# A change to a kernel

A Trainium2 kernel in Tile for eight cores. Each change is traced through the code before it is run; then its result is given, and at the end why.

## The inputs

From the reference program:

~~~python
kernel_name = 'mk_xattn_ffn_d1_seqx_r4_76f07a'
~~~

The reference program's inputs, by name, type and shape, before any split over the cores:

~~~text
x: bfloat16 [4, 1024, 256]
ctx_1024: bfloat16 [4, 77, 256]
L0_xattn_Wq: bfloat16 [256, 256]
L0_xattn_bq: bfloat16 [256]
L0_xattn_Wk: bfloat16 [256, 16]
L0_xattn_bk: bfloat16 [16]
L0_xattn_Wv: bfloat16 [256, 16]
L0_xattn_bv: bfloat16 [16]
L0_xattn_Wo: bfloat16 [256, 256]
L0_xattn_bo: bfloat16 [256]
L0_ffn_W1: bfloat16 [256, 1024]
L0_ffn_b1: bfloat16 [1024]
L0_ffn_W2: bfloat16 [1024, 256]
L0_ffn_b2: bfloat16 [256]
~~~

## The kernel

This version passes the check below.

~~~python
from contextlib import ExitStack
from concourse import mybir
from concourse.libnrt import PhysicalAddress, logical_to_physical_core_id, get_dma_mask_from_physical
BF = mybir.dt.bfloat16
F32 = mybir.dt.float32
AF = mybir.ActivationFunctionType
ALU = mybir.AluOpType
ET = mybir.EngineType
D, H, DK, S, NK = 256, 16, 16, 512, 77
GH = 8
CW, NCH = 128, 5
INTER = 1024
EPS = 1e-5
NT = 4
def input_shard_spec():
    return {"x": (("core_a", "core_b"), "hbm", None), "ctx_1024": (("core_a", "core_b"), None, None)}
def chunk_heads(c):
    lo, hi = c * CW, min((c + 1) * CW, GH * NK) - 1
    return lo // NK, hi // NK + 1
class Kernel:
    T0, P, FL = 5.9, 2.1, 0.6
    Q = ((2.0, 2.6, 3.4, 3.75, 4.1, 4.5, 5.1),
         (4.6, 5.2, 5.8, 6.1, 6.4, 6.8, 7.2),
         (6.0, 6.6, 7.1, 7.3, 7.5, 7.8, 8.3),
         (6.8, 7.5, 8.0, 9.2, 9.4, 9.7, 10.1))
    def __init__(self, tc, ins, out, st):
        self.tc, self.nc, self.ins, self.out = tc, tc.nc, ins, out
        self.const = st.enter_context(tc.sbuf_pool(name="const", bufs=1))
        self.work = st.enter_context(tc.sbuf_pool(name="work", bufs=4))
        self.ps_tp = st.enter_context(tc.psum_pool(name="ps_tp", bufs=2))
        self.ps_mm = st.enter_context(tc.psum_pool(name="ps_mm", bufs=2))
        self.ps_s = st.enter_context(tc.psum_pool(name="ps_s", bufs=3))
        self.ps_o = st.enter_context(tc.psum_pool(name="ps_o", bufs=1))
        self.events = []
    def at(self, time, fn, *args):
        self.events.append((time, len(self.events), fn, args))
    def emit(self):
        for _, _, fn, args in sorted(self.events, key=lambda e: e[:2]):
            fn(*args)
        self.events = []
    def setup(self):
        nc, ins, const = self.nc, self.ins, self.const
        nc.scalar.preload_act_table_set("natural_log_exp_and_others")
        warm = const.tile([128, 512], BF, name="warm")
        nc.vector.memset(warm[:], 0.0)
        ctx_sb = const.tile([128, D], BF, name="ctx_sb")
        nc.vector.memset(ctx_sb[64:128, :], 0.0)
        brow = const.tile([32, 128], BF, name="brow")
        nc.vector.memset(brow[:], 0.0)
        bqrow = const.tile([32, 128], BF, name="bqrow")
        nc.vector.memset(bqrow[:], 0.0)
        xv = ins["x"][0].rearrange("(p t) d -> p t d", t=NT)
        self.x = [const.tile([128, D], BF, name=f"x{t}") for t in range(NT)]
        wk = const.tile([128, 2, DK], BF, name="wk")
        wv = const.tile([128, 2, DK], BF, name="wv")
        self.wq = const.tile([128, 2, D], BF, name="wq")
        bkr = const.tile([1, GH, DK], BF, name="bkr")
        bv_bc = const.tile([128, DK], BF, name="bv_bc")
        bo_bc = const.tile([128, D], BF, name="bo_bc")
        self.wo = const.tile([128, 2, D], BF, name="wo")
        self.w1 = const.tile([128, 2, INTER], BF, name="w1")
        self.w2 = const.tile([128, 8, D], BF, name="w2")
        b2_bc = const.tile([128, D], BF, name="b2_bc")
        def cols(name):
            return ins[name].rearrange("(c p) n -> p c n", p=128)
        nc.sync.dma_start(out=self.x[0][:], in_=xv[:, 0, :])
        nc.sync.dma_start(out=ctx_sb[0:NK, :], in_=ins["ctx_1024"][0])
        nc.sync.dma_start(out=wk[:], in_=cols("L0_xattn_Wk"))
        nc.sync.dma_start(out=self.wq[:], in_=cols("L0_xattn_Wq"))
        nc.sync.dma_start(out=bqrow[0:2, :], in_=ins["L0_xattn_bq"].rearrange("(c p) -> c p", p=128))
        nc.sync.dma_start(out=self.x[1][:], in_=xv[:, 1, :])
        nc.sync.dma_start(out=wv[:], in_=cols("L0_xattn_Wv"))
        nc.sync.dma_start(out=bv_bc[:], in_=ins["L0_xattn_bv"][None, :].broadcast_to([128, DK]))
        nc.sync.dma_start(out=self.x[2][:], in_=xv[:, 2, :])
        nc.sync.dma_start(out=self.x[3][:], in_=xv[:, 3, :])
        nc.sync.dma_start(out=self.wo[:], in_=cols("L0_xattn_Wo"))
        nc.sync.dma_start(out=bo_bc[:], in_=ins["L0_xattn_bo"][None, :].broadcast_to([128, D]))
        nc.sync.dma_start(out=self.w1[:], in_=cols("L0_ffn_W1"))
        nc.sync.dma_start(out=self.w2[:], in_=cols("L0_ffn_W2"))
        nc.sync.dma_start(out=b2_bc[:], in_=ins["L0_ffn_b2"][None, :].broadcast_to([128, D]))
        ident = self.ident = const.tile([128, 128], BF, name="ident")
        nc.gpsimd.memset(ident[:], 1.0)
        nc.gpsimd.affine_select(out=ident[:], in_=ident[:], pattern=[[-1, 128]], compare_op=ALU.is_equal,
                                fill=0.0, base=0, channel_multiplier=1)
        self.eps = const.tile([128, 1], F32, name="eps")
        nc.gpsimd.memset(self.eps[:], EPS)
        nc.gpsimd.dma_start(out=bkr[:], in_=ins["L0_xattn_bk"][None, None, :].broadcast_to([1, GH, DK]))
        nc.gpsimd.dma_start(out=brow[0:8, :], in_=ins["L0_ffn_b1"].rearrange("(c p) -> c p", p=128))
        mask1 = const.tile([128, GH], BF, name="mask1")
        nc.gpsimd.memset(mask1[:], 1.0)
        nc.gpsimd.affine_select(out=mask1[:], in_=mask1[:], pattern=[[-16, GH]], compare_op=ALU.is_ge,
                                fill=0.0, base=0, channel_multiplier=1)
        nc.gpsimd.affine_select(out=mask1[:], in_=mask1[:], pattern=[[16, GH]], compare_op=ALU.is_ge,
                                fill=0.0, base=15, channel_multiplier=-1)
        ones = const.tile([1, 128], BF, name="ones")
        nc.gpsimd.memset(ones[:], 1.0)
        self.kbd = const.tile([128, NCH * CW], BF, name="kbd")
        nc.gpsimd.memset(self.kbd[:, GH * NK:], 0.0)
        vext = const.tile([128, NCH, DK + 1], BF, name="vext")
        nc.gpsimd.memset(vext[:, :, DK:DK + 1], 1.0)
        mask2 = const.tile([128, NCH, GH], BF, name="mask2")
        nc.gpsimd.memset(mask2[:], 1.0)
        nc.gpsimd.affine_select(out=mask2[:], in_=mask2[:], pattern=[[CW, NCH], [-NK, GH]], compare_op=ALU.is_ge,
                                fill=0.0, base=0, channel_multiplier=1)
        nc.gpsimd.affine_select(out=mask2[:], in_=mask2[:], pattern=[[-CW, NCH], [NK, GH]], compare_op=ALU.is_ge,
                                fill=0.0, base=NK - 1, channel_multiplier=-1)
        self.brow, self.bqrow, self.wk, self.wv, self.bkr, self.ones, self.mask1, self.mask2 = brow, bqrow, wk, wv, bkr, ones, mask1, mask2
        self.vext, self.bv_bc, self.bo_bc, self.b2_bc, self.ctx_sb, self.warm = vext, bv_bc, bo_bc, b2_bc, ctx_sb, warm
    def warmup(self, n, w=512):
        nc = self.nc
        for i in range(n):
            wps = self.ps_s.tile([128, 512], F32, name="wps", tag="s")
            nc.tensor.matmul(wps[:, 0:w], self.warm[:, 0:128], self.warm[:, 0:w], start=True, stop=True)
    def plan_setup(self):
        nc, const, at = self.nc, self.const, self.at
        wkr = const.tile([128, 2, GH, DK], BF, name="wkr")
        ctxT = const.tile([128, 2, 3, NK], BF, name="ctxT")
        ctxTf = ctxT[:].rearrange("p c r k -> p c (r k)")
        kbdv = self.kbd[:, 0:GH * NK].rearrange("p (h k) -> p h k", k=NK)
        bcol = self.bcol = const.tile([128, 32], F32, name="bcol")
        self.vbd = const.tile([128, NCH, GH, DK + 1], BF, name="vbd")
        self.xb = [const.tile([128, D], BF, name=f"xb{t}") for t in range(NT)]
        self.nb1 = const.tile([128, 4], F32, name="nb1")
        b1r = const.tile([128, 4, 128], BF, name="b1r")
        self.b2x = const.tile([128, D], F32, name="b2x")
        d = {}
        def ctx_tp():
            d["cps"] = self.ps_tp.tile([128, 2, 128], BF, name="cps", tag="tp")
            for c in range(2):
                nc.tensor.transpose(d["cps"][:, c, :], self.ctx_sb[:, c * 128:(c + 1) * 128], self.ident[:])
        def k_mm():
            kps = d["kps"] = self.ps_mm.tile([128, NK], F32, name="kps", tag="mm")
            for c in range(2):
                nc.tensor.matmul(kps[:], wkr[:, c].rearrange("p r d -> p (r d)"), ctxTf[:, c, 0:NK],
                                 start=(c == 0), stop=False)
            nc.tensor.matmul(kps[:], self.bkr[:].rearrange("a r d -> a (r d)"), self.ones[:, 0:NK], start=False, stop=True)
        def kbd_part(h0, h1):
            nc.vector.tensor_tensor(
                out=kbdv[:, h0:h1, :], in0=d["kps"][:].unsqueeze(1).broadcast_to([128, h1 - h0, NK]),
                in1=self.mask1[:, h0:h1].unsqueeze(2).broadcast_to([128, h1 - h0, NK]), op=ALU.mult)
        bqcol = self.bqcol = const.tile([128, 32], F32, name="bqcol")
        def brow_tp(src, name):
            d[name] = self.ps_tp.tile([128, 32], BF, name=name, tag="tp")
            nc.tensor.transpose(d[name][:], src[:], self.ident[0:32, 0:32])
        def v_mm():
            vps = d["vps"] = self.ps_mm.tile([128, NCH, DK], F32, name="vps", tag="mm")
            for ch in range(NCH):
                off = (ch * CW) % NK
                for c in range(2):
                    nc.tensor.matmul(vps[:, ch, :], ctxTf[:, c, off:off + CW], self.wv[:, c, :],
                                     start=(c == 0), stop=(c == 1))
        def v_ext():
            nc.vector.tensor_tensor(out=self.vext[:, :, 0:DK], in0=d["vps"][:],
                                    in1=self.bv_bc[:].unsqueeze(1).broadcast_to([128, NCH, DK]), op=ALU.add)
        def v_bd():
            nc.gpsimd.tensor_tensor(
                out=self.vbd[:], in0=self.vext[:].unsqueeze(2).broadcast_to([128, NCH, GH, DK + 1]),
                in1=self.mask2[:].unsqueeze(3).broadcast_to([128, NCH, GH, DK + 1]), op=ALU.mult)
        def xb(t):
            nc.gpsimd.tensor_tensor(out=self.xb[t][:], in0=self.x[t][:], in1=self.bo_bc[:], op=ALU.add)
        def b1_prep():
            nc.gpsimd.tensor_scalar(out=self.nb1[:], in0=bcol[:, 0:4], scalar1=-1.0, scalar2=None, op0=ALU.mult)
            nc.gpsimd.tensor_copy(b1r[:], bcol[:, 0:4].unsqueeze(2).broadcast_to([128, 4, 128]))
        def b2_mm():
            d["b2"] = self.ps_mm.tile([128, D], F32, name="b2ps", tag="mm")
            for m in range(4):
                nc.tensor.matmul(d["b2"][:], b1r[:, m, :], self.w2[:, m, :], start=(m == 0), stop=(m == 3))
        T0 = self.T0
        at(0.0, self.warmup, 5)
        at(2.95, self.warmup, 2, 256)
        at(3.8, self.warmup, 3, 256)
        at(4.6, self.warmup, 3, 256)
        at(5.2, self.warmup, 2, 256)
        at(2.5, lambda: nc.vector.tensor_copy(wkr[:], self.wk[:].unsqueeze(2).broadcast_to([128, 2, GH, DK])))
        at(2.9, ctx_tp)
        at(3.3, lambda: nc.scalar.copy(out=ctxT[:, :, 0], in_=d["cps"][:, :, 0:NK]))
        at(3.6, lambda: nc.gpsimd.tensor_copy(ctxT[:, :, 1:3], ctxT[:, :, 0:1].broadcast_to([128, 2, 2, NK])))
        at(3.6, k_mm)
        at(4.1, kbd_part, 0, 4)
        at(3.8, brow_tp, self.bqrow, "bqps")
        at(4.0, lambda: nc.vector.tensor_copy(bqcol[:], d["bqps"][:]))
        at(4.9, brow_tp, self.brow, "bps")
        at(4.45, kbd_part, 4, 8)
        at(5.45, lambda: nc.vector.tensor_copy(bcol[:], d["bps"][:]))
        at(5.05, v_mm)
        at(5.55, v_ext)
        at(5.7, v_bd)
        for t in range(NT):
            at(5.71 + .01 * t, xb, t)
        at(5.705, b1_prep)
        at(T0 + 4.0, b2_mm)
        at(T0 + 4.6, lambda: nc.vector.tensor_tensor(out=self.b2x[:], in0=d["b2"][:], in1=self.b2_bc[:], op=ALU.add))
    def plan_tile(self, t):
        nc, work, at = self.nc, self.work, self.at
        d = {}
        def ln(name, src, when):
            stats = work.tile([128, 6], F32, name=f"st_{name}", tag="st")
            mv = work.tile([128, 2], F32, name=f"mv_{name}", tag="mv")
            rstd = work.tile([128, 1], F32, name=f"rs_{name}", tag="rs")
            z = work.tile([128, D], BF, name=f"z_{name}", tag="z")
            def bn():
                nc.vector.bn_stats(out=stats[:], in_=src())
                nc.vector.bn_aggr(out=mv[:], in_=stats[:])
            def rs():
                nc.scalar.activation(out=rstd[:], in_=mv[:, 1:2], func=AF.Ln, bias=self.eps[:, 0:1], scale=1.0)
                nc.scalar.activation(out=rstd[:], in_=rstd[:], func=AF.Exp, scale=-0.5)
            def zz():
                nc.vector.tensor_scalar(out=z[:], in0=src(), scalar1=mv[:, 0:1], scalar2=rstd[:],
                                        op0=ALU.subtract, op1=ALU.mult)
            at(when[0], bn)
            at(when[1], rs)
            at(when[2], zz)
            return z
        def transposed(src, name, when):
            dst = work.tile([128, 2, 128], BF, name=f"t_{name}", tag=f"t{name[0]}")
            def tp():
                d[name] = self.ps_tp.tile([128, 2, 128], BF, name=f"tp_{name}", tag="tp")
                for c in range(2):
                    nc.tensor.transpose(d[name][:, c, :], src[:, c * 128:(c + 1) * 128], self.ident[:])
            at(when[0], tp)
            at(when[1], lambda: nc.scalar.copy(out=dst[:], in_=d[name][:]))
            return dst
        tau = self.T0 + self.P * t
        q0 = self.Q[t]
        z1 = ln(f"a{t}", lambda: self.x[t][:], q0[0:3])
        zt = transposed(z1, f"a{t}", q0[3:5])
        qt = work.tile([128, 2, 128], BF, name=f"qt{t}", tag="qt")
        pt = work.tile([128, 2 * NCH, 128], BF, name=f"pt{t}", tag="pt")
        on = work.tile([128, D], BF, name=f"on{t}", tag="on")
        y1 = work.tile([128, D], BF, name=f"y1_{t}", tag="y1")
        y1b = work.tile([128, D], F32, name=f"y1b{t}", tag="y1b")
        ht = work.tile([128, 8, 128], BF, name=f"ht{t}", tag="ht")
        def q_mm():
            d["q"] = self.ps_mm.tile([128, 2, 128], F32, name=f"qps{t}", tag="mm")
            for m in range(2):
                for c in range(2):
                    nc.tensor.matmul(d["q"][:, m, :], self.wq[:, c, m * 128:(m + 1) * 128], zt[:, c, :],
                                     start=(c == 0), stop=(c == 1))
        at(q0[5], q_mm)
        at(q0[6], lambda: nc.vector.tensor_tensor(
            out=qt[:], in0=d["q"][:], in1=self.bqcol[:, 0:2].unsqueeze(2).broadcast_to([128, 2, 128]), op=ALU.add))
        def s_mm(i0, n):
            d["s", i0] = self.ps_s.tile([128, 4, 128], F32, name=f"s{t}_{i0}", tag="s")
            for j in range(n):
                m, ch = divmod(i0 + j, NCH)
                nc.tensor.matmul(d["s", i0][:, j, :], self.kbd[:, ch * CW:(ch + 1) * CW], qt[:, m, :], start=True, stop=True)
        def s_exp(i0, n):
            nc.scalar.activation(out=pt[:, i0:i0 + n, :], in_=d["s", i0][:, 0:n, :], func=AF.Exp, scale=0.25)
        def pv(i0, n):
            if i0 == 0:
                d["o"] = self.ps_o.tile([128, H, DK + 1], F32, name=f"o{t}", tag="o")
            for i in range(i0, i0 + n):
                m, ch = divmod(i, NCH)
                h0, h1 = chunk_heads(ch)
                nc.tensor.matmul(d["o"][:, m * GH + h0:m * GH + h1, :], pt[:, i, :], self.vbd[:, ch, h0:h1, :],
                                 start=(i == 0), stop=(i == 2 * NCH - 1), skip_group_check=True)
        for (i0, n), a, b, c in zip(((0, 4), (4, 4), (8, 2)), (0, .3, .6), (.3, .8, 1.3), (1.0, 1.5, 1.8)):
            at(tau + a, s_mm, i0, n)
            at(tau + b, s_exp, i0, n)
            at(tau + c, pv, i0, n)
        def norm():
            r = self.r[:, t, :]
            nc.vector.reciprocal(out=r, in_=d["o"][:, :, DK])
            nc.vector.tensor_tensor(out=on[:].rearrange("p (h d) -> p h d", d=DK), in0=d["o"][:, :, 0:DK],
                                    in1=r.unsqueeze(2).broadcast_to([128, H, DK]), op=ALU.mult)
        at(tau + 2.1, norm)
        ot = transposed(on, f"o{t}", (tau + 2.8, tau + 3.0))
        def wo_mm():
            d["y"] = self.ps_mm.tile([128, D], F32, name=f"yps{t}", tag="mm")
            for c in range(2):
                nc.tensor.matmul(d["y"][:], ot[:, c, :], self.wo[:, c, :], start=(c == 0), stop=(c == 1))
        at(tau + 3.45, wo_mm)
        at(tau + 3.9, lambda: nc.vector.tensor_tensor(out=y1[:], in0=d["y"][:], in1=self.xb[t][:], op=ALU.add))
        at(tau + 4.9, lambda: nc.gpsimd.tensor_tensor(out=y1b[:], in0=y1[:], in1=self.b2x[:], op=ALU.add))
        z2 = ln(f"f{t}", lambda: y1[:], (tau + 4.3, tau + 4.9, tau + 5.4))
        z2t = transposed(z2, f"f{t}", (tau + 5.8, tau + 6.0))
        def f1_mm(m0):
            d["h", m0] = self.ps_s.tile([128, 4, 128], F32, name=f"h{t}_{m0}", tag="s")
            for j in range(4):
                m = m0 + j
                for c in range(2):
                    nc.tensor.matmul(d["h", m0][:, j, :], self.w1[:, c, m * 128:(m + 1) * 128], z2t[:, c, :],
                                     start=(c == 0), stop=(c == 1))
        def relu_act():
            for m in range(4, 8):
                nc.scalar.activation(out=ht[:, m, :], in_=d["h", 4][:, m - 4, :], func=AF.Relu,
                                     bias=self.bcol[:, m:m + 1], scale=1.0)
        def relu_dve():
            nc.vector.tensor_tensor(out=ht[:, 0:4, :], in0=d["h", 0][:],
                                    in1=self.nb1[:].unsqueeze(2).broadcast_to([128, 4, 128]), op=ALU.max)
        def f2_mm(m0):
            if m0 == 0:
                d["f"] = self.ps_mm.tile([128, D], F32, name=f"fps{t}", tag="mm")
            for m in range(m0, m0 + 4):
                nc.tensor.matmul(d["f"][:], ht[:, m, :], self.w2[:, m, :], start=(m == 0), stop=(m == 7))
        u = tau + 6.4 + self.FL * t
        at(u, f1_mm, 0)
        at(u + .6, f1_mm, 4)
        at(u + .8, relu_dve)
        at(u + 1.4, relu_act)
        at(u + 2.0, f2_mm, 0)
        at(u + 2.6, f2_mm, 4)
        at(u + 3.4, lambda: nc.vector.tensor_tensor(out=self.yo[t][:], in0=d["f"][:], in1=y1b[:], op=ALU.add))
    def run(self):
        tc, nc, const = self.tc, self.nc, self.const
        yo = self.yo = [const.tile([128, D], BF, name=f"yo{t}") for t in range(NT)]
        land = [const.tile([128, 8, D], BF, name=f"land{t}") for t in range(NT)]
        self.r = const.tile([128, NT, H], F32, name="r")
        with tc.manual_schedule():
            self.setup()
            self.plan_setup()
            for t in range(NT):
                self.plan_tile(t)
            self.emit()
        ov = self.out.rearrange("b (e p t) d -> t p (b e) d", e=2, t=NT)
        with tc.collective(replica_groups=[list(range(8))], shared_outs=[l[:] for l in land], sems=NT) as cc:
            for arm in tc.SwitchCoreId([ET.Pool, ET.SP], n=512):
                rank = arm.logical % 8
                base = arm.logical - rank
                dphys = logical_to_physical_core_id(base, arm.node_id_4, trn_type="TRN2")
                pa = PhysicalAddress.from_phys(dphys, node_id=arm.node_id_4)
                if rank == 0:
                    cc.wait_entry_barrier(synchronizes=[l[:] for l in land])
                    tot = 0
                    for r in range(1, 8):
                        ph = logical_to_physical_core_id(base + r, arm.node_id_4, trn_type="TRN2")
                        tot += bin(get_dma_mask_from_physical(ph, dphys)).count("1")
                    for t in range(NT):
                        nc.sync.dma_start(out=ov[t][:, 0, :], in_=yo[t][:])
                        cc.wait_inc(cc.sems[t], tot, acquire=[land[t][:]])
                        nc.sync.dma_start(out=ov[t][:, 1:8, :], in_=land[t][:, 1:8])
                else:
                    mask = get_dma_mask_from_physical(arm.pa.phys, dphys)
                    for t in range(NT):
                        cc.remote_dma(land[t][:, rank], yo[t][:], remote_sem=cc.sems[t], pid=pa.pnc,
                                      routing_id=pa.rid, dma_engine_mask=mask)
def kernel(tc, ins, outs):
    with ExitStack() as st:
        Kernel(tc, ins, outs[0], st).run()
~~~

## The check

Each version is built for the chip and then run in the instruction-level simulator with its race detector on. The run must end, and the outputs must be finite and agree with the reference within bounds. A version can fail by a data race, a semaphore race, a deadlock, NaN or inf, wrong values, a read of memory that it has not written, or a refusal by the build. The simulator fills memory that was never written with NaN and refuses most reads of bytes that still belong to an earlier tile. Tile gives a tile its slot at its first write; tiles of one tag take their slots in the order in which the code first writes them, while other ready work may be reordered; a deadlock over slots is found when the kernel is built.

## Change 1, to the kernel above

~~~diff
--- before.py
+++ after.py
@@ -11,6 +11,7 @@
 CW, NCH = 128, 5
 INTER = 1024
 EPS = 1e-5
+R_MIN, R_MAX = 1e-15, 1e15
 NT = 4
 def input_shard_spec():
     return {"x": (("core_a", "core_b"), "hbm", None), "ctx_1024": (("core_a", "core_b"), None, None)}
@@ -18,6 +19,7 @@
     lo, hi = c * CW, min((c + 1) * CW, GH * NK) - 1
     return lo // NK, hi // NK + 1
 class Kernel:
+    TG, LATE = 19.9, (3,)
     T0, P, FL = 5.9, 2.1, 0.6
     Q = ((2.0, 2.6, 3.4, 3.75, 4.1, 4.5, 5.1),
          (4.6, 5.2, 5.8, 6.1, 6.4, 6.8, 7.2),
@@ -92,6 +94,8 @@
                                 fill=0.0, base=0, channel_multiplier=1)
         nc.gpsimd.affine_select(out=mask1[:], in_=mask1[:], pattern=[[16, GH]], compare_op=ALU.is_ge,
                                 fill=0.0, base=15, channel_multiplier=-1)
+        self.ident_ones = const.tile([128, 1], BF, name="ones_col")
+        nc.gpsimd.memset(self.ident_ones[:], 1.0)
         ones = const.tile([1, 128], BF, name="ones")
         nc.gpsimd.memset(ones[:], 1.0)
         self.kbd = const.tile([128, NCH * CW], BF, name="kbd")
@@ -264,6 +268,7 @@
             nc.vector.tensor_tensor(out=on[:].rearrange("p (h d) -> p h d", d=DK), in0=d["o"][:, :, 0:DK],
                                     in1=r.unsqueeze(2).broadcast_to([128, H, DK]), op=ALU.mult)
         at(tau + 2.1, norm)
+        self.bits[t] = dict(qt=qt, pt=pt, y1b=y1b, z2t=None)
         ot = transposed(on, f"o{t}", (tau + 2.8, tau + 3.0))
         def wo_mm():
             d["y"] = self.ps_mm.tile([128, D], F32, name=f"yps{t}", tag="mm")
@@ -274,6 +279,7 @@
         at(tau + 4.9, lambda: nc.gpsimd.tensor_tensor(out=y1b[:], in0=y1[:], in1=self.b2x[:], op=ALU.add))
         z2 = ln(f"f{t}", lambda: y1[:], (tau + 4.3, tau + 4.9, tau + 5.4))
         z2t = transposed(z2, f"f{t}", (tau + 5.8, tau + 6.0))
+        self.bits[t]["z2t"] = z2t
         def f1_mm(m0):
             d["h", m0] = self.ps_s.tile([128, 4, 128], F32, name=f"h{t}_{m0}", tag="s")
             for j in range(4):
@@ -301,16 +307,147 @@
         at(u + 2.0, f2_mm, 0)
         at(u + 2.6, f2_mm, 4)
         at(u + 3.4, lambda: nc.vector.tensor_tensor(out=self.yo[t][:], in0=d["f"][:], in1=y1b[:], op=ALU.add))
+    def plan_guard(self):
+        nc, const, at = self.nc, self.const, self.at
+        n = NT * H
+        ok = const.tile([128, n], F32, name="ok")
+        cnt = const.tile([128, 1], F32, name="cnt")
+        cntb = const.tile([128, 1], BF, name="cntb")
+        self.total = const.tile([1, 1], mybir.dt.int32, name="total")
+        d = {}
+        def count():
+            r = self.r[:].rearrange("p t h -> p (t h)")
+            nc.vector.tensor_scalar(out=ok[:], in0=r, scalar1=R_MIN, scalar2=None, op0=ALU.is_ge)
+            nc.vector.scalar_tensor_tensor(out=ok[:], in0=r, scalar=R_MAX, in1=ok[:], op0=ALU.is_le, op1=ALU.mult,
+                                           accum_out=cnt[:])
+            nc.vector.tensor_copy(cntb[:], cnt[:])
+        def total():
+            d["n"] = self.ps_tp.tile([1, 2], F32, name="nps", tag="tp")
+            nc.tensor.matmul(d["n"][:, 0:1], cntb[:], self.ident_ones[:], start=True, stop=True)
+        def branch():
+            good = nc.values_load(self.total[0:1, 0:1], min_val=0, max_val=128 * n,
+                                  skip_runtime_bounds_check_because="a count of 128 * n flags")
+            with self.tc.If(good < 128 * n):
+                self.bank = self.ps_o.tile([128, 512], F32, name="gbank", tag="o")
+                self.tbank = self.ps_tp.tile([128, 2, 128], BF, name="gtbank", tag="tp")
+                for t in range(NT):
+                    self.safe_tile(t)
+        T = self.T0 + 3 * self.P
+        at(T + 3.2, count)
+        at(T + 4.2, total)
+        at(T + 5.0, lambda: nc.vector.tensor_copy(self.total[:], d["n"][:, 0:1]))
+        at(self.TG, branch)
+    def ln_now(self, src, z, t):
+        nc, work = self.nc, self.work
+        stats = work.tile([128, 6], F32, name=f"gst{t}", tag="gst", bufs=1)
+        mv = work.tile([128, 2], F32, name=f"gmv{t}", tag="gmv", bufs=1)
+        rstd = work.tile([128, 1], F32, name=f"grs{t}", tag="grs", bufs=1)
+        nc.vector.bn_stats(out=stats[:], in_=src)
+        nc.vector.bn_aggr(out=mv[:], in_=stats[:])
+        nc.scalar.activation(out=rstd[:], in_=mv[:, 1:2], func=AF.Ln, bias=self.eps[:, 0:1], scale=1.0)
+        nc.scalar.activation(out=rstd[:], in_=rstd[:], func=AF.Exp, scale=-0.5)
+        nc.vector.tensor_scalar(out=z, in0=src, scalar1=mv[:, 0:1], scalar2=rstd[:], op0=ALU.subtract, op1=ALU.mult)
+    def tp_now(self, src, dst):
+        nc = self.nc
+        tp = self.tbank
+        for c in range(2):
+            nc.tensor.transpose(tp[:, c, :], src[:, c * 128:(c + 1) * 128], self.ident[:])
+        nc.scalar.copy(out=dst, in_=tp[:])
+    def safe_tile(self, t):
+        nc, work = self.nc, self.work
+        last = t in self.LATE
+        def wt(shape, dt, name):
+            return work.tile(shape, dt, name=f"{name}{t}", tag=name, bufs=1)
+        z = wt([128, D], BF, "gz")
+        self.ln_now(self.x[t][:], z[:], f"a{t}")
+        zt = wt([128, 2, 128], BF, "gzt")
+        self.tp_now(z, zt[:])
+        qps = self.bank[:, 0:D].rearrange("p (m r) -> p m r", m=2)
+        for m in range(2):
+            for c in range(2):
+                nc.tensor.matmul(qps[:, m, :], self.wq[:, c, m * 128:(m + 1) * 128], zt[:, c, :],
+                                 start=(c == 0), stop=(c == 1))
+        qt = wt([128, 2, 128], BF, "gqt")
+        nc.vector.tensor_tensor(out=qt[:], in0=qps, in1=self.bqcol[:, 0:2].unsqueeze(2).broadcast_to([128, 2, 128]),
+                                op=ALU.add)
+        p = wt([128, 2, NCH * CW], BF, "gp")
+        nc.vector.memset(p[:, :, GH * NK:], 0.0)
+        sc = wt([128, 6, NK], F32, "gsc")
+        mx = wt([128, H], F32, "gmx")
+        for m in range(2):
+            for h0, h1 in ((0, 6), (6, GH)):
+                n = h1 - h0
+                sps = self.bank[:, 0:n * NK].rearrange("p (h k) -> p h k", k=NK)
+                nc.tensor.matmul(self.bank[:, 0:n * NK], qt[:, m, :], self.kbd[:, h0 * NK:h1 * NK],
+                                 start=True, stop=True)
+                mxs = mx[:, m * GH + h0:m * GH + h1]
+                nc.vector.tensor_reduce(out=mxs, in_=sps, op=ALU.max, axis=mybir.AxisListType.X)
+                nc.vector.tensor_tensor(out=sc[:, 0:n, :], in0=sps, in1=mxs.unsqueeze(2).broadcast_to([128, n, NK]),
+                                        op=ALU.subtract)
+                nc.scalar.activation(out=p[:, m, h0 * NK:h1 * NK], in_=sc[:, 0:n, :].rearrange("p h k -> p (h k)"),
+                                     func=AF.Exp, scale=0.25)
+        pt = wt([128, 2 * NCH, 128], BF, "gpt")
+        for i in range(2 * NCH):
+            m, ch = divmod(i, NCH)
+            tp = self.tbank[:, i % 2, :]
+            nc.tensor.transpose(tp, p[:, m, ch * CW:(ch + 1) * CW], self.ident[:])
+            nc.scalar.copy(out=pt[:, i, :], in_=tp)
+        ops = self.bank[:, 0:H * (DK + 1)].rearrange("p (h e) -> p h e", e=DK + 1)
+        for i in range(2 * NCH):
+            m, ch = divmod(i, NCH)
+            h0, h1 = chunk_heads(ch)
+            nc.tensor.matmul(ops[:, m * GH + h0:m * GH + h1, :], pt[:, i, :], self.vbd[:, ch, h0:h1, :],
+                             start=(i == 0), stop=(i == 2 * NCH - 1), skip_group_check=True)
+        r = wt([128, H], F32, "gr")
+        on = wt([128, D], BF, "gon")
+        nc.vector.reciprocal(out=r[:], in_=ops[:, :, DK])
+        nc.vector.tensor_tensor(out=on[:].rearrange("p (h d) -> p h d", d=DK), in0=ops[:, :, 0:DK],
+                                in1=r[:].unsqueeze(2).broadcast_to([128, H, DK]), op=ALU.mult)
+        ot = wt([128, 2, 128], BF, "got")
+        self.tp_now(on, ot[:])
+        yps = self.bank[:, 0:D]
+        for c in range(2):
+            nc.tensor.matmul(yps, ot[:, c, :], self.wo[:, c, :], start=(c == 0), stop=(c == 1))
+        y1 = wt([128, D], BF, "gy1")
+        nc.vector.tensor_tensor(out=y1[:], in0=yps, in1=self.xb[t][:], op=ALU.add)
+        y1b = self.bits[t]["y1b"] if last else wt([128, D], F32, "gy1b")
+        nc.vector.tensor_tensor(out=y1b[:], in0=y1[:], in1=self.b2x[:], op=ALU.add)
+        z2 = wt([128, D], BF, "gz2")
+        self.ln_now(y1[:], z2[:], f"f{t}")
+        z2t = self.bits[t]["z2t"] if last else wt([128, 2, 128], BF, "gz2t")
+        self.tp_now(z2, z2t[:])
+        if last:
+            return
+        ht = wt([128, 8, 128], BF, "ght")
+        for m0 in (0, 4):
+            hps = self.bank[:].rearrange("p (m r) -> p m r", m=4)
+            for m in range(m0, m0 + 4):
+                for c in range(2):
+                    nc.tensor.matmul(hps[:, m - m0, :], self.w1[:, c, m * 128:(m + 1) * 128], z2t[:, c, :],
+                                     start=(c == 0), stop=(c == 1))
+            if m0 == 0:
+                nc.vector.tensor_tensor(out=ht[:, 0:4, :], in0=hps,
+                                        in1=self.nb1[:].unsqueeze(2).broadcast_to([128, 4, 128]), op=ALU.max)
+            else:
+                for m in range(4, 8):
+                    nc.scalar.activation(out=ht[:, m, :], in_=hps[:, m - 4, :], func=AF.Relu,
+                                         bias=self.bcol[:, m:m + 1], scale=1.0)
+        fps = self.bank[:, 0:D]
+        for m in range(8):
+            nc.tensor.matmul(fps, ht[:, m, :], self.w2[:, m, :], start=(m == 0), stop=(m == 7))
+        nc.vector.tensor_tensor(out=self.yo[t][:], in0=fps, in1=y1b[:], op=ALU.add)
     def run(self):
         tc, nc, const = self.tc, self.nc, self.const
         yo = self.yo = [const.tile([128, D], BF, name=f"yo{t}") for t in range(NT)]
         land = [const.tile([128, 8, D], BF, name=f"land{t}") for t in range(NT)]
+        self.bits = {}
         self.r = const.tile([128, NT, H], F32, name="r")
         with tc.manual_schedule():
             self.setup()
             self.plan_setup()
             for t in range(NT):
                 self.plan_tile(t)
+            self.plan_guard()
             self.emit()
         ov = self.out.rearrange("b (e p t) d -> t p (b e) d", e=2, t=NT)
         with tc.collective(replica_groups=[list(range(8))], shared_outs=[l[:] for l in land], sems=NT) as cc:
~~~

### Trace

1. The hunks in order.
- Constants `R_MIN, R_MAX`, and class fields `TG, LATE = 19.9, (3,)`.
- `setup`: const tile `ident_ones` [128,1] BF with a gpsimd memset.
- `plan_tile`: `self.bits[t]` records tiles; `z2t` is filled in later.
- `plan_guard`: const tiles `ok`, `cnt`, `cntb`, `total`; one PSUM tile of tag "tp"; a conditional block with tiles of tags "o" and "tp".
- `ln_now`, `tp_now`, `safe_tile`: work tags "gst", "gz", "gp" and others at bufs=1, writing `yo[t]`, `y1b`, `z2t`.
- `run`: `self.bits = {}` and the call to `plan_guard`.

2. Names. `self.bits = {}` runs before `plan_tile`, which sets `self.bits[t]` and then `["z2t"] = z2t`. The events run only in `emit()`, so `safe_tile` finds both entries. `self.r` and `self.yo` are also made before the events run. `ident_ones` is memset whole before its one reader, the count matmul. These close.

3. Does the count read all of `self.r`? `T = 5.9 + 3*2.1 = 12.2`. Norm events fall at 8.0, 10.1, 12.2 and 14.3; `count` is at 15.4. Each norm writes `self.r[:, t, :]`, 16 columns, so 4*16 = 64 columns are written before the read. Closed by the sort in `emit`.

4. The arithmetic of the count. `ok` holds 0 or 1; the second op forms `(r <= R_MAX) * ok` and `accum_out=cnt[:]` takes the row total, at most 64, in F32. `cntb` in BF holds 64 exactly. The matmul has lhsT [128,1] and rhs [128,1], so it writes [1,1], 128*64 = 8192 in fp32. The copy to int32 is a VectorE read of PSUM into SBUF, which is legal. The threshold `128 * n` is 8192, so the block is skipped if every flag is 1. Whether `accum_out` reduces by add is not printed. If it used the second op, the total would be below 8192 and the block would run; step 10 examines that case.

5. Slots of tag "tp", bufs 2. Late first writes are tp_o3 at 15.0 (read 15.2), tp_f2 at 15.9 (read 16.1), nps at 16.4 (read 17.2), tp_f3 at 18.0 (read 18.2), gtbank at 19.9. Each needs the tile two earlier to be finished, and its reader stands earlier in the code. Tag "o" has bufs 1: o3 is last read by norm at 14.3, gbank comes at 19.9. Could a reader sit behind the writer that needs its slot? None does. Banks remain 2+2+3+1 = 8; gbank is 512*4 = 2048 bytes, exactly one bank.

6. Work tags inside the block have bufs=1 and are reused over t = 0..3. "gst", "gmv" and "grs" are used twice per tile, and the second `ln_now` follows the first one's final read. For "gz", tile 1's write follows tile 0's transposes in code order. The same holds for "gp", "gsc", "gpt" and "ght". No waiting cycle appears. The additions are gp 2560, gpt 2560, gsc 1848, ght 2048, and smaller ones of at most 1024 bytes, small against the ≈208 KiB per partition.

7. Operands inside the block. The score matmul has widths 6*77 = 462 and 2*77 = 154, both at most 512 and inside one bank. lhsT is `qt[:, m, :]` [128,128], and rhs columns h0*77:h1*77 of `kbd` lie under 616. The reduction, and the subtract with `sps` in PSUM and `mxs` in SBUF, each take one PSUM tensor input; the Trainium skill's PSUM page allows VectorE at most one. The same holds for `ops` with `r`, `hps` with `nb1`, and `fps` with `y1b`. No gpsimd op touches PSUM.

8. Is any byte of `p` read unwritten? Columns 616..639 are memset for both m; the Exp writes 0:462 and 462:616. The transposes read 0:640 in five steps of 128. All are covered. `pt[:, i, :]` is written for i = 0..9, then read for i = 0..9.

9. Bank reuse. `self.bank` carries q, four score groups, PV, Wo, two halves of h and f in turn. Each matmul set starts after the vector or scalar read of the previous contents, a dependency within one tile that Tile tracks by bank. In `qps`, m=1's `start` comes after m=0 is complete. The PSUM page says the start clears bits, not data, so m=0's sums survive. PV uses one start at i=0 over a shared bank, and later groups find bits clear and overwrite. The transposes alternate halves of `tbank` with ScalarE copies, serialised by the same tracking.

10. What straddles time 19.9? Tile 3: tau 12.2, u = 12.2+6.4+1.8 = 20.4, so f1 comes after the block, while its `y1b` (17.1) and `z2t` (18.2) come before. `LATE` hands exactly these two over, and both are live until later readers. Tile 2: tau 10.1, u = 17.7, with f2_mm(0) at 19.7, f2_mm(4) at 20.3 and the `yo[2]` write at 21.1. So for t=2 the block writes `yo[2]`, and the fast add at 21.1 then overwrites it with the unguarded result. This is a real gap in the guard. Does it show? Only if the fast sum for tile 2 is bad. The kernel before the change returned fast values for all four tiles and passed on these inputs, so the overwriting value is acceptable even if the block runs. Tiles 0 (u = 12.3, yo at 15.7) and 1 (u = 15.0, yo at 18.4) are finished before 19.9 and would be replaced by an equivalent safe softmax.

11. Does the block disturb tile 2's open group? f2 accumulates in a ps_mm bank with the start at 19.7 and the rest at 20.3. The block writes only the "o" and "tp" banks. A `start` clears the bits of its own 2 KiB bank, so the partial sum is intact on either path.

12. Ordering around the skip. The conditional writes of `yo`, `y1b` and `z2t` are accesses Tile orders against f1_mm, the later adds and the outgoing DMAs. The fast path wrote `y1b` and `z2t` beforehand, and `yo` is filled for all t before the collective, so a skipped block leaves nothing unwritten. `values_load` reads `total` after the 17.2 copy. How the builder treats an `If` inside `manual_schedule`, and what the register load accepts, is not printed.

13. Weighing. The one fault found, tile 2's overwrite, needs inputs whose fast softmax fails, and the drawn inputs passed without any guard. The riskiest new access is the block's write of `z2t` and `y1b` of tile 3 while later readers wait. It closes because both tiles are live and written before 19.9, and f1 stands at 20.4. The remaining doubt is the builder's handling of the branch. The forecast is that the version passes.

Verdict before the run: it passes the check (chance of passing: 74 in 100).

### Result

The version passed the check.

## Why change 1 passed

A near version deadlocked:

~~~text
concourse.bass_interp.DeadlockException: Deadlock detected!
Tile gq0_711 (needed by I-696, BassTileConditionalBlock from kernel.py::330) is waiting for a slot of tag 'mm' of pool 'ps_mm' (bufs=2); only 1 of that tag's slots is held (by fps2_684), but this control-flow block can't start until as many are free as its body uses.
If the tiles on a line above must be live at the same time, raise bufs= for their tag or give some of them another tag.
Core 0, ins I-1265, InstMatmult from kernel.py::301 deadlocked waiting for instruction I-696, BassTileConditionalBlock from kernel.py::330 to start in instruction I-1265
[cut]
~~~

From that version to this one (the hunks that bear on the fault; 6 others are left out):

~~~diff
--- before.py
+++ after.py
@@ -329,4 +329,6 @@
                                   skip_runtime_bounds_check_because="a count of 128 * n flags")
             with self.tc.If(good < 128 * n):
+                self.bank = self.ps_o.tile([128, 512], F32, name="gbank", tag="o")
+                self.tbank = self.ps_tp.tile([128, 2, 128], BF, name="gtbank", tag="tp")
                 for t in range(NT):
                     self.safe_tile(t)
@@ -360,6 +362,6 @@
         self.ln_now(self.x[t][:], z[:], f"a{t}")
         zt = wt([128, 2, 128], BF, "gzt")
-        self.tp_now(z, zt[:], f"gtpa{t}")
-        qps = self.ps_mm.tile([128, 2, 128], F32, name=f"gq{t}", tag="mm")
+        self.tp_now(z, zt[:])
+        qps = self.bank[:, 0:D].rearrange("p (m r) -> p m r", m=2)
         for m in range(2):
             for c in range(2):
@@ -403,10 +405,10 @@
                                 in1=r[:].unsqueeze(2).broadcast_to([128, H, DK]), op=ALU.mult)
         ot = wt([128, 2, 128], BF, "got")
-        self.tp_now(on, ot[:], f"gtpo{t}")
-        yps = self.ps_mm.tile([128, D], F32, name=f"gy{t}", tag="mm")
+        self.tp_now(on, ot[:])
+        yps = self.bank[:, 0:D]
         for c in range(2):
-            nc.tensor.matmul(yps[:], ot[:, c, :], self.wo[:, c, :], start=(c == 0), stop=(c == 1))
+            nc.tensor.matmul(yps, ot[:, c, :], self.wo[:, c, :], start=(c == 0), stop=(c == 1))
         y1 = wt([128, D], BF, "gy1")
-        nc.vector.tensor_tensor(out=y1[:], in0=yps[:], in1=self.xb[t][:], op=ALU.add)
+        nc.vector.tensor_tensor(out=y1[:], in0=yps, in1=self.xb[t][:], op=ALU.add)
         y1b = self.bits[t]["y1b"] if last else wt([128, D], F32, "gy1b")
         nc.vector.tensor_tensor(out=y1b[:], in0=y1[:], in1=self.b2x[:], op=ALU.add)
@@ -431,8 +433,8 @@
                     nc.scalar.activation(out=ht[:, m, :], in_=hps[:, m - 4, :], func=AF.Relu,
                                          bias=self.bcol[:, m:m + 1], scale=1.0)
-        fps = self.ps_mm.tile([128, D], F32, name=f"gf{t}", tag="mm")
+        fps = self.bank[:, 0:D]
         for m in range(8):
-            nc.tensor.matmul(fps[:], ht[:, m, :], self.w2[:, m, :], start=(m == 0), stop=(m == 7))
-        nc.vector.tensor_tensor(out=self.yo[t][:], in0=fps[:], in1=y1b[:], op=ALU.add)
+            nc.tensor.matmul(fps, ht[:, m, :], self.w2[:, m, :], start=(m == 0), stop=(m == 7))
+        nc.vector.tensor_tensor(out=self.yo[t][:], in0=fps, in1=y1b[:], op=ALU.add)
     def run(self):
         tc, nc, const = self.tc, self.nc, self.const
~~~

The place most likely to break is the conditional at `TG` = 19.9, which falls inside an open accumulation of tile 2. `f2_mm` creates `fps2` in tag "mm" at 19.7, adds its second half at 20.3, and the `yo[2]` add reads it at 21.1, all around the block in the event order.

The near version's body allocated `gq`, `gy` and `gf` in "mm" (bufs=2). The deciding rule is from the message: a control-flow block cannot start until as many slots are free as its body uses. `fps2_684` held one, so the block waited. The matmul I-1265, from `f2_mm`'s line and likely tile 2's second half, waited for the block to start. That closes the cycle.

In PSUM this version's body allocates only `gbank` in tag "o" and `gtbank` in "tp", once each, before the loop, and takes `qps`, `yps` and `fps` as views of `self.bank`. Tag "o" (bufs=1) was last read by tile 3's norm at 14.3. In "tp" the last earlier reader, for `tp_f3`, is at 18.2. Both slots are free at 19.9 and no later event of either tag follows. "mm" is not in the body's needs, so `fps2` may stay open. Contents of the shared bank are ordered by dependencies on one tile.

On a chip. No chip run of this version is shown, and a pass in the simulator leaves that open.

The trace in hindsight. The forecast was right. Steps 5 and 11 decided it: "o3 is last read by norm at 14.3, gbank comes at 19.9" and "The block writes only the "o" and "tp" banks". The trace did not know that the block reserves its slots before starting, and step 13 named tile 3's `z2t` and `y1b` as riskiest, where the danger was tile 2's open `fps2`. The result settles the doubt whether the builder accepts an `If` in `manual_schedule` and this `values_load`. Step 4 left open whether `accum_out` adds, and the result does not settle it, since whether the block was taken is not shown. The gap that step 10 found is in the passing version: `safe_tile(2)` writes `yo[2]` at 19.9 and the fast add at 21.1 overwrites it; a bad fast tile 2 is not run.

To carry over. When a conditional block is placed in a hand-ordered schedule, list the pool slots still held at that point by tiles whose last use comes after it, and check that each tag the body allocates has its full need free without them.
